# A change to a kernel

A Trainium2 kernel in raw Bass. Each change is traced through the code before it is run; then its result is given, and at the end why.

## The inputs

From the reference program:

~~~python
kernel_name = 'mk_early_fusion_d2_tok_img768_r4_3024fa'
~~~

The reference program's inputs, by name, type and shape:

~~~text
x: float32 [16, 3, 128, 128]
txt: float32 [16, 32, 192]
L0_tok_ln_weight: float32 [3840]
L0_tok_ln_bias: float32 [3840]
L0_tok_proj_weight: float32 [192, 3840]
L0_tok_proj_bias: float32 [192]
L0_attn_W_reduce: float32 [192, 96]
L0_attn_b_reduce: float32 [96]
L0_attn_W_qkv: float32 [96, 288]
L0_attn_b_qkv: float32 [288]
L0_attn_W_proj: float32 [96, 192]
L0_attn_b_proj: float32 [192]
L0_ffn_w_router: float32 [192, 8]
L0_ffn_wi: float32 [8, 192, 768]
L0_ffn_wo: float32 [8, 768, 192]
L1_attn_w_qkv: float32 [576, 192]
L1_attn_w_proj: float32 [192, 192]
L1_attn_b_proj: float32 [192]
L1_ffn_slot_params: float32 [192, 8, 4]
L1_ffn_scale: float32 []
L1_ffn_W_down: float32 [8, 192, 24]
L1_ffn_b_down: float32 [8, 24]
L1_ffn_W_up: float32 [8, 24, 192]
L1_ffn_b_up: float32 [8, 192]
~~~

## The kernel

This version passes the check below. Parts that the changes do not touch are left out, as marked.

~~~python
from contextlib import ExitStack
import concourse.bass as bass
from concourse import mybir
ALU = mybir.AluOpType
ACT = mybir.ActivationFunctionType
F32 = mybir.dt.float32
AX_X = mybir.AxisListType.X
B, C, IMG, PATCH = 16, 3, 128, 16
SIDE = IMG // PATCH
IMG_TOK = SIDE * SIDE
TXT_TOK = 32
N = IMG_TOK + TXT_TOK
D = 192
HD = D // 2
PAIRS = B // 2
# ... lines 16 to 28 left out
E, F = 8, 768
# ... lines 30 to 33 left out
SLOTS = PAIRS * CAP
NS, PS_, HS = 8, 4, 24
NP = NS * PS_
LN_EPS = 1e-5
# ... lines 38 to 40 left out
CONSTS = [("ident", 128), ("ones", 128), ("tri", 96), ("l1mask", 96), ("iota", CAP), ("vmask", 32),
          ("upmask", 2 * NS), ("rev", E), ("mult", KT), ("headmask", GRP)]
# ... lines 43 to 47 left out
def build(nc, xin, xhalo, txt, wtok, wtok2, lnw, lnb, tokbias, consts, wred, bred, wqkv0, bqkv0, wproj0, bproj0,
          wrouter, wi, wo, wq1, wkv1, wproj1, bproj1, slots, lscale, wdown, bdown, wup, bup, out):
    with ExitStack() as ctx:
        def sb(name, shape, dt=F32):
            return ctx.enter_context(nc.sbuf_tensor("sb_" + name, shape, dt))
        sems = {}
        def sem(name):
            if name not in sems:
                sems[name] = ctx.enter_context(nc.semaphore(name))
            return sems[name]
# ... lines 58 to 64 left out
        shared = sb("w_tok_e_out", [128, PAIRS * E // 2, D])
        w_tok = shared[:, 0:W_TILES]
        w_tok2 = sb("w_tok2", [HALO2, D])
        ln_w = sb("ln_w", [128, W_TILES + 1])
        ln_b = sb("ln_b", [128, W_TILES + 1])
        shared2 = sb("tok_xeT", [128, 2 * E * PAIRS * CAP])
        nx = 2 * KT * 128
        x_k = shared2[:, 0:nx].rearrange("k (q t n) -> k q t n", q=2, t=KT)
        x_sq = shared2[:, nx:2 * nx].rearrange("k (q t n) -> k q t n", q=2, t=KT)
        w_eff = shared2[:, 2 * nx:2 * nx + KT * (D + 1)].rearrange("k (t n) -> k t n", t=KT)
        tok_bias = sb("tok_bias", [128, D])
        bias_row = sb("bias_row", [128, D])
# ... lines 77 to 83 stand in the diff
        b_qkv0 = sb("b_qkv0", [C1, 3])
        w_proj0 = sb("w_proj0", [C1, D])
# ... lines 86 to 93 stand in the diff
        xrT = sb("xrT", [C1, 2, 2 * N])
        xr_rep = sb("xr_rep", [C1, 2, 2 * SEGS, GRP, SEG])
        qT = sb("qT", [C1, 2, 2, SEGS, PADSEG])
        k_exp = sb("k_exp", [C1, 2, GRP, 2 * N])
        smax = sb("smax", [128, 2, NGRP, 2 * GRP])
        ssum = sb("ssum", [128, 2, NGRP, 2 * GRP])
        oT = sb("oT", [C1, 2, 2 * N])
        shared4 = sb("hidT_attn", [128, 2 * FT * SLOTS])
        v_exp = shared4[0:GRP * SEG, 0:1536].rearrange("k (q p s c) -> k q p s c", q=2, p=2, s=SEGS)
        prob = shared4[:, 1536:1536 + 1152].rearrange("t (q g p k) -> t q g p k", q=2, g=NGRP, p=2)
        probT = shared4[0:GRP * SEG, 2688:2688 + 1536].rearrange("k (q p g t) -> k q p g t", q=2, p=2, g=NGRP)
        w_router = sb("w_router", [HD, 2, E])
# ... lines 106 to 117 left out
        xeT = shared2[0:HD].rearrange("k (a e g c) -> k a e g c", a=2, e=E, g=PAIRS)
# ... lines 119 to 121 left out
        e_out = shared[:].rearrange("s (g e) d -> s g e d", g=PAIRS)
# ... lines 123 to 136 left out
        slot_s = sb("slot_s", [HD, 6, 2 * PS_])
# ... lines 138 to 144 left out
        soft_st = sb("soft_rows_stat", [N, 12, 4])
# ... lines 146 to 161 left out
        def flip(dst, src):
            rows = src.shape[0]
            return nc.tensor.transpose(dst, src, ident[0:rows, 0:rows])
        block = ctx.enter_context(nc.Block())
        @block.sync
        def _(sp):
# ... lines 168 to 178 left out
            for dst, src in [(w_red[:], wred), (b_red[:], bred), (w_qkv0[:], wqkv0), (b_qkv0[:], bqkv0),
                             (w_proj0[:], wproj0), (b_proj0[:], bproj0.partition_broadcast(N)),
                             (w_router[:], wrouter)]:
                sp.dma_start(dst, src).then_inc(sem("attn0_in"), 16)
            with sp.Fori(1, PAIRS // 2) as i:
# ... lines 184 to 187 left out
            for dst, src in [(w_q1[:], wq1), (w_kv1[:], wkv1), (w_proj1[:], wproj1),
                             (b_proj1[:], bproj1.partition_broadcast(N)), (slot_raw[:], slots),
                             (l_scale[:], lscale.partition_broadcast(HD)), (w_down[:], wdown), (b_down[:], bdown),
                             (w_up[:], wup), (b_up[:], bup)]:
                sp.dma_start(dst, src).then_inc(sem("layer1_in"), 16)
            with sp.Fori(0, E // 2) as i:
                for q in range(2):
                    sp.wait_ge(sem("eo_ps"), i * 4 + 2 * q + 2)
                    sp.dma_start(wi_sl[:, q], wi[bass.ds(i * 2 + q, 1)]).then_inc(sem(f"wexp_in{q}"), 16)
                    sp.dma_start(wo_sl[:, q], wo[bass.ds(i * 2 + q, 1)]).then_inc(sem(f"wexp_in{q}"), 16)
            out_v = out.rearrange("b t d -> t b d")
            for b in range(0, B, 4):
                sp.wait_ge(sem("y_added"), b + 4)
                sp.dma_start(out_v[:, b:b + 4], h[:, b:b + 4]).then_inc(sem("stored"), 16)
# ... lines 202 to 207 stand in the diff
            gp.memset(h_all[:, 0:4], 0.0).then_inc(sem("pads_zero"), 1)
            gp.memset(h_all[:, B + 4:B + 8], 0.0).then_inc(sem("pads_zero"), 1)
# ... lines 210 to 240 stand in the diff
            pe.sem_inc(sem("eo_ps"), 4)
            pe.sem_inc(sem("b_h"), 2)
            pe.wait_ge(sem("lnwb_in"), 32)
            for t in range(W_TILES):
                if t in W_CHUNKS:
                    pe.wait_ge(sem(f"wtok_in{W_CHUNKS.index(t)}"), 16)
                nc.tensor.matmul(PS[:, 0, 0:D], ln_b[:, t:t + 1].to_broadcast([128, 128]), w_tok[:, t],
                                 start=(t == 0), stop=False)
            pe.wait_ge(sem("wtok2_in"), 16)
            nc.tensor.matmul(PS[:, 0, 0:D], ln_b[0:HALO2, W_TILES:W_TILES + 1].to_broadcast([HALO2, 128]), w_tok2[:],
                             start=False, stop=True).then_inc(sem("bias_row_ps"), 1)
            pe.wait_ge(sem("cst_in"), 16)
# ... lines 253 to 258 left out
            with pe.Fori(0, PAIRS // 2) as i:
                for q in range(2):
# ... lines 261 to 267 left out
                    for t in range(KT):
                        rows = 128 if t < KT - 1 else HALO2
                        mm = nc.tensor.matmul(PS[:, 2 + q, 200:201], x_sq[0:rows, q, t], const("mult")[0:rows, t:t + 1],
# ... lines 271 to 292 left out
            with pe.Fori(0, B // 4) as i:
# ... lines 294 to 312 left out
                pe.wait_ge(sem("r_mv"), i * 4 + 4)
# ... lines 314 to 366 left out
            for k, p, terms in [(0, 0, [(tri, first[:, 0])]),
# ... lines 368 to 371 left out
                dst = PS[0:N, 3, (k * 2 + p) * PAIRS * E:(k * 2 + p + 1) * PAIRS * E]
                for j, (lhs, rhs) in enumerate(terms):
                    if (k, p, j) == (1, 0, 2):
                        pe.wait_ge(sem("r_choice"), 2)
                    mm = nc.tensor.matmul(dst, lhs, rhs, start=(j == 0), stop=(j == len(terms) - 1))
            mm.then_inc(sem("r_count_ps"), 1)
            with pe.Fori(0, PAIRS // 2) as i:
# ... lines 379 to 388 left out
            pe.wait_ge(sem("xeT"), 2 * PAIRS + 4)
            with pe.Fori(0, E // 2) as i:
                for q in range(2):
# ... lines 392 to 399 left out
                    for half in range(2):
                        pe.wait_ge(sem("e_out"), i * 8 + 4 * q + 2 * half + 2)
                        for gp_ in range(2):
                            for f in range(FT):
                                if half == 0 and gp_ == 0:
                                    pe.wait_ge(sem("hidT"), i * 2 * FT + q * FT + f + 3)
                                for z in range(2):
                                    g = half * 4 + gp_ * 2 + z
                                    mm = nc.tensor.matmul(PS[64 * z:64 * z + CAP, 2 + half, gp_ * D:(gp_ + 1) * D],
# ... lines 409 to 486 left out
            with pe.Fori(0, LAST) as i:
# ... lines 488 to 563 left out
                if j > 0:
                    soft_hidden(j - 1)
                soft_inputs(j)
            soft_hidden(3)
            pe.wait_ge(sem("s_hidm"), 2)
            for j in range(3):
                slot_outputs(j)
            for b in range(4):
                token_outputs(b)
            pe.wait_ge(sem("s_hidm"), 4)
            slot_outputs(3)
            for b in range(4, B):
# ... lines 576 to 614 stand in the diff
                    nc.scalar.copy(xnT[:, q].rearrange("k a t -> k (a t)"), PS[0:HD, 4 * q + 3, 0:4 * N]
                                   ).then_inc(sem("r_xnT"), 1)
                for q in range(2):
                    act.wait_ge(sem("r_logit_ps"), i * 2 + q + 1)
                    nc.scalar.copy(logits_all[:, bass.ds(i * 4 + 2 * q, 2), :],
                                   PS[0:N, 4 * q + 3, 4 * N:4 * N + 2 * E].rearrange("t (p e) -> t p e", p=2)
                                   ).then_inc(sem("r_logit"), 1)
            with act.Fori(0, B // 4) as i:
                for q in range(2):
                    act.wait_ge(sem("a_xnT_ps"), i * 2 + q + 1)
                    nc.scalar.copy(xnT[:, q].rearrange("k a t -> k (a t)"), PS[0:HD, 4 * q, 0:4 * N]).then_inc(sem("a_xnT"), 1)
                for q in range(2):
                    act.wait_ge(sem("a_xr_ps"), i * 2 + q + 1)
                    nc.scalar.activation(xrT[:, q], PS[0:C1, 4 * q + 1, 0:2 * N], ACT.Identity, bias=b_red[:]
                                         ).then_inc(sem("a_xrT"), 1)
                for q in range(2):
# ... lines 631 to 637 stand in the diff
                                         PS[0:C1, 4 * q, 0:2 * N].rearrange("c (p s t) -> c p s t", p=2, s=SEGS),
                                         ACT.Identity, bias=b_qkv0[:, 0:1]).then_inc(sem("a_qT"), 1)
                for q in range(2):
# ... lines 641 to 647 stand in the diff
                        nc.scalar.copy(probT[:, q, p].rearrange("k g t -> k (g t)"),
                                       PS[0:GRP * SEG, 4 * q + (0 if p else 3), 0:NGRP * 128]).then_inc(sem("a_probT"), 1)
                for q in range(2):
# ... lines 651 to 659 stand in the diff
                for q in range(2):
                    for dh in range(2):
                        act.wait_ge(sem("disp_ps"), i * 4 + 2 * q + dh + 5)
# ... lines 663 to 670 stand in the diff
                        act.wait_ge(sem("hid_ps"), i * 2 * FT + q * FT + f + 1)
                        if f == 0:
                            act.wait_ge(sem("eo_ps"), i * 4 + 2 * q + 2)
                        nc.scalar.activation(hidT[:, q, f], PS[:, f % 2, 0:SLOTS], ACT.Relu).then_inc(sem("hidT"), 1)
            def drain_comb(i):
                for q in range(2):
                    for p in range(2):
# ... lines 678 to 686 stand in the diff
                    nc.scalar.copy(xnT[:, q].rearrange("k a t -> k (a t)"), PS[0:HD, 4 * q + 3, 0:4 * N]
                                   ).then_inc(sem("b_xnT"), 1)
            def drain_keys(i):
                for q in range(2):
                    for p in range(2):
                        act.wait_ge(sem("b_kv"), i * 4 + 2 * q + p + 1)
                        nc.scalar.activation(abs_k[:, q, p], PS[0:N, 4 * q + p, 0:D], ACT.Abs).then_inc(sem("b_absk"), 1)
                    act.wait_ge(sem("b_q_ps"), i * 2 + q + 1)
                    nc.scalar.copy(q1T[:, q].rearrange("k a t -> k (a t)"), PS[0:HD, 4 * q + 2, 0:4 * N]).then_inc(sem("b_q1T"), 1)
            def drain_outputs(i):
                for q in range(2):
# ... lines 698 to 706 stand in the diff
                    act.wait_ge(sem("s_xt_ps"), j)
                nc.scalar.copy(dsp[:], PS[0:N, 5, 0:128]).then_inc(sem("s_dsp"), 1)
                act.wait_ge(sem("s_cmbT_ps"), j + 1)
                nc.scalar.copy(cmbT[:, j], PS[:, 6, 0:N]).then_inc(sem("s_cmbT"), 1)
            def soft_drain_inputs(j):
                act.wait_ge(sem("s_xt_ps"), j + 1)
# ... lines 713 to 738 stand in the diff
                if j > 1:
                    act.wait_ge(sem("s_dsp_ps"), j - 1)
                nc.scalar.activation(dspT[:, j % 2], PS[:, 4, 0:N], ACT.Exp, bias=d_st[:, 0:1],
                                     accum_out=d_st[:, 1:2]).then_inc(sem("s_dexp"), 1)
                act.wait_ge(sem("s_csub"), j + 1)
                nc.scalar.activation(cmb[:, j % 2], cmb[:, j % 2], ACT.Exp).then_inc(sem("s_cexp"), 1)
                if j > 0:
                    soft_drain_inputs(j - 1)
            def soft_gelu(part):
                a, b = DONE[part]
                act.wait_ge(sem("s_hid_ps"), b)
                for mh in range(2):
                    nc.scalar.activation(hidS[:, mh, a * 128:b * 128], PS[0:HD, (1, 7)[mh], a * 128:b * 128], ACT.Gelu,
                                         bias=b_down[:, mh:mh + 1]).then_inc(sem("s_gelu"), 1)
            soft_drain(3)
            soft_gelu(0)
            soft_drain_inputs(3)
# ... lines 756 to 772 stand in the diff
            for t in range(KT - 1):
                shifts = range(5 * t, 5 * t + 5) if t < KT_IN else range(5 * t, 5 * t + 1)
                for k in shifts:
                    if k > 0 and k in W_CHUNKS:
                        ve.wait_ge(sem(f"wtok_in{W_CHUNKS.index(k)}"), 16)
                    dst = w_eff[:, t, 0:D]
                    if k == shifts[0]:
                        ins = ve.tensor_scalar(dst, w_tok[:, k], ln_w[:, k:k + 1], None, ALU.mult)
                    else:
                        ve.wait_ge(sem("fold"), n)
                        ins = ve.scalar_tensor_tensor(dst, w_tok[:, k], ln_w[:, k:k + 1], dst, ALU.mult, ALU.add)
                    if k == shifts[-1]:
                        ins.then_inc(sem("w_eff"), 1)
                    else:
                        ins.then_inc(sem("fold"), 1)
                        n += 1
            ve.wait_ge(sem("wtok2_in"), 16)
            ve.tensor_scalar(w_eff[0:HALO2, KT - 1, 0:D], w_tok2[:], ln_w[0:HALO2, W_TILES:W_TILES + 1], None,
                             ALU.mult).then_inc(sem("w_eff"), 1)
            ve.wait_ge(sem("bias_row_ps"), 1)
            ve.wait_ge(sem("tokbias_in"), 16)
            ve.tensor_tensor(bias_row[:], PS[:, 0, 0:D], tok_bias[:], ALU.add).then_inc(sem("bias_row"), 1)
            ve.wait_ge(sem("col_sum_ps"), 1)
            ve.tensor_copy(col_sum[:], PS[:, 1, 0:D]).then_inc(sem("bias_row"), 1)
# ... lines 797 to 803 stand in the diff
                    ve.tensor_scalar(st[:, 0:1], ps[:, D:D + 1], -1.0 / PATCH_DIM, None, ALU.mult).then_inc(sem("tok_m"), 1)
                    ve.tensor_scalar(st[:, 1:2], ps[:, 200:201], 1.0 / PATCH_DIM, None, ALU.mult).then_inc(sem("tok_m"), 1)
                    ve.wait_ge(sem("tok_m"), i * 6 + q * 3 + 2)
                    ve.tensor_tensor(st[:, 2:3], st[:, 0:1], st[:, 0:1], ALU.mult).then_inc(sem("tok_m"), 1)
                    ve.wait_ge(sem("tok_m"), i * 6 + q * 3 + 3)
# ... lines 809 to 816 stand in the diff
                        ve.scalar_tensor_tensor(h[0:IMG_TOK, bass.ds(i * 4 + 2 * q + p, 1), :].rearrange("t b d -> t (b d)"),
                                                tok_mid[rows], st[rows, 9:10], bias_row[rows], ALU.mult, ALU.add
                                                ).then_inc(sem("h_tok"), 1)
            def moments(i, np_, name, base, per, at=4):
                stand(ve)
                for p in range(np_):
                    ve.bn_stats(stat6[:, p], h_all[:, bass.ds(i * np_ + (at + p), 1), :].rearrange("t b d -> t (b d)")
                                ).then_inc(sem("stat6"), 1)
                for p in range(np_):
                    ve.wait_ge(sem("stat6"), i * per + (base + p + 1))
                    stand(ve)
                    ve.bn_aggr(mv[:, p], stat6[:, p]).then_inc(sem(name + "_mv"), 1)
            def normalize(i, np_, name, dst, scale, at=4):
# ... lines 830 to 846 stand in the diff
            hm = const("headmask", C1).unsqueeze(2).to_broadcast([C1, GRP, 2 * N])
# ... lines 848 to 861 stand in the diff
                route_moments(i)
                for q in range(2):
                    ve.wait_ge(sem("a_qk_ps"), i * 2 + q + 1)
                    ve.scalar_tensor_tensor(k_exp[:, q], PS[0:C1, 4 * q, 2 * N:4 * N].unsqueeze(1).to_broadcast([C1, GRP, 2 * N]),
                                            b_qkv0[:, 1:2], hm, ALU.add, ALU.mult).then_inc(sem("a_kexp"), 1)
                route_norm(i)
                for q in range(2):
                    for p in range(2):
                        ve.wait_ge(sem("a_v_ps"), i * 4 + 2 * q + p + 1)
                        ve.tensor_tensor(v_exp[:, q, p].rearrange("k s (g c) -> k (s g) c", g=NGRP),
                                         PS[0:GRP * SEG, 4 * q + 2 + p, 0:SEGS * C1].rearrange("k (a c) -> k a c", c=32),
                                         vm.unsqueeze(1).to_broadcast([GRP * SEG, SEGS * NGRP, 32]), ALU.mult
# ... lines 874 to 883 left out
                for q in range(2):
                    pr = prob[:, q].rearrange("q g p (h k) -> q g (p h) k", k=SEG)
                    ve.wait_ge(sem("a_exp"), i * 2 + q + 1)
                    ve.tensor_reduce(ssum[:, q], pr, AX_X, ALU.add).then_inc(sem("a_sum"), 1)
# ... lines 888 to 890 left out
                    ve.tensor_tensor(pr, pr, ssum[:, q].unsqueeze(3).to_broadcast(every_key), ALU.mult
                                     ).then_inc(sem("a_prob"), 1)
                ve.wait_ge(sem("a_xnT_ps"), i * 2 + 2)
                norm_rest(i + 1)
                for q in range(2):
                    ve.wait_ge(sem("a_proj_ps"), i * 2 + q + 1)
                    ve.wait_ge(sem("h_biased"), i * 4 + 4)
                    hp = h[:, bass.ds(i * 4 + 2 * q, 2), :]
                    ve.tensor_tensor(hp, hp, PS[0:N, 4 * q + 2, 0:2 * D].rearrange("t (p d) -> t p d", p=2), ALU.add
                                     ).then_inc(sem("a_h"), 1)
                ve.wait_ge(sem("r_kept"), i + 1)
                ve.wait_ge(sem("r_xnT_ps"), i * 2 + 2)
# ... lines 903 to 909 stand in the diff
            def then(ins):
                step[0] += 1
                ins.then_inc(sem("r_step"), 1)
                ve.wait_ge(sem("r_step"), step[0])
            rev = const("rev", N).unsqueeze(1).to_broadcast([N, B, E])
            ve.wait_ge(sem("r_logit"), PAIRS + 2)
            then(ve.tensor_reduce(r_top[:, 0], logits[:], AX_X, ALU.max))
            ve.tensor_tensor(r_e[:, 0], logits[:], wide(r_top[:, 0]), ALU.subtract).then_inc(sem("r_shift"), 1)
            def pick(src, best, tmp, dst):
                then(ve.tensor_tensor(tmp, src, wide(best), ALU.is_equal))
                then(ve.tensor_tensor(tmp, tmp, rev, ALU.mult))
                then(ve.tensor_reduce(r_top[:, 1], tmp, AX_X, ALU.max))
                return ve.tensor_tensor(dst, tmp, wide(r_top[:, 1]), ALU.is_equal)
            pick(logits[:], r_top[:, 0], r_e[:, 5], r_e[:, 2]).then_inc(sem("r_first"), 1)
            ve.wait_ge(sem("r_first"), 1)
            then(ve.scalar_tensor_tensor(r_e[:, 3], r_e[:, 2], -3e38, logits[:], ALU.mult, ALU.add))
# ... lines 926 to 929 left out
            then(ve.tensor_reduce(r_top[:, 3], r_e[:, 1], AX_X, ALU.add))
            then(ve.reciprocal(r_top[:, 4], r_top[:, 3]))
            then(ve.tensor_tensor(r_e[:, 0], r_e[:, 1], wide(r_top[:, 4]), ALU.mult))
            then(ve.tensor_tensor(r_e[:, 5], r_e[:, 2], r_e[:, 4], ALU.add))
            then(ve.tensor_tensor(gate_of[:], r_e[:, 0], r_e[:, 5], ALU.mult))
            ve.wait_ge(sem("r_count_ps"), 1)
            count = PS[0:N, 3, 0:4 * PAIRS * E].rearrange("t (k p g e) -> t k g p e", k=2, p=2, g=PAIRS)
            four = lambda x: x.rearrange("t (g p) e -> t g p e", p=2)
            then(ve.tensor_tensor(four(r_e[:, 0]), four(r_e[:, 2]), count[:, 0], ALU.mult))
            then(ve.tensor_tensor(four(r_e[:, 1]), four(r_e[:, 4]), count[:, 1], ALU.mult))
            then(ve.scalar_tensor_tensor(slot_of[:], r_e[:, 0], -1.0, r_e[:, 1], ALU.add, ALU.add))
            iota = const("iota", N).unsqueeze(1).to_broadcast([N, E, CAP])
            def place(b):
                return slot_of[:, bass.ds(b, 1), :].rearrange("t b e -> t (b e)").unsqueeze(2).to_broadcast([N, E, CAP])
            with ve.Fori(0, PAIRS // 2) as i:
                for q in range(2):
                    ve.wait_ge(sem("disp_ps"), i * 4 + 2 * q + 2)
                    for p in range(2):
                        ve.tensor_tensor(onehot[:, q, p].rearrange("t (e c) -> t e c", e=E), iota,
                                         place(i * 4 + (2 * q + p)), ALU.is_equal).then_inc(sem("onehot"), 1)
            ve.wait_ge(sem("layer1_in"), 16 * 10)
            ve.tensor_tensor(slot_sq[:], slot_raw[:], slot_raw[:], ALU.mult).then_inc(sem("slot_step"), 1)
            ve.wait_ge(sem("slot_step"), 1)
            ve.tensor_reduce(slot_s[:, 3].rearrange("k (a s) -> k a s", a=2),
# ... lines 954 to 961 stand in the diff
            ve.wait_ge(sem("slot_step"), 4)
            ve.reciprocal(slot_s[:, 2], slot_s[:, 1]).then_inc(sem("slot_step"), 1)
            ve.wait_ge(sem("slot_step"), 5)
            ve.tensor_scalar(slot_s[:, 5], slot_s[:, 2], l_scale[:], None, ALU.mult).then_inc(sem("slot_step"), 1)
            ve.wait_ge(sem("slot_step"), 6)
            for a in range(2):
                ve.tensor_tensor(slot_n[:, a].rearrange("k (n s) -> k n s", n=NS),
                                 slot_raw[:, a].rearrange("k (n s) -> k n s", n=NS),
                                 slot_s[:, 5, a * PS_:(a + 1) * PS_].unsqueeze(1).to_broadcast([HD, NS, PS_]), ALU.mult
                                 ).then_inc(sem("slot_n"), 1)
            ve.wait_ge(sem("pads_zero"), 5)
            def build_comb(i):
                for q in range(2):
                    for p in range(2):
# ... lines 976 to 980 left out
                        ve.tensor_tensor(cm, cm, g, ALU.mult).then_inc(sem("comb"), 1)
            build_comb(0)
            ve.wait_ge(sem("pads_zero"), 4)
            with ve.Fori(0, E // 2) as i:
                for q in range(2):
                    for half in range(2):
                        ve.wait_ge(sem("eo_ps"), i * 4 + 2 * q + half + 5)
                        for z in range(2):
                            ve.tensor_copy(
                                e_out[64 * q:64 * q + CAP, half * 4 + z:half * 4 + z + 3:2, bass.ds(i, 1)].rearrange("s g e d -> s g (e d)"),
                                PS[64 * z:64 * z + CAP, 2 + half, 0:2 * D].rearrange("s (g d) -> s g d", g=2)
                            ).then_inc(sem("e_out"), 1)
            ve.wait_ge(sem("layer1_in"), 16 * 10)
            l1m = const("l1mask", HD)
            ve.wait_ge(sem("pads_zero"), 5)
            def add_combined(i):
                for q in range(2):
                    ve.wait_ge(sem("moe_ps"), i * 2 + q + 1)
                    hp = h[:, bass.ds(i * 4 + 2 * q, 2), :]
                    ve.tensor_tensor(hp, hp, PS[0:N, 4 * q + 2, 0:2 * D].rearrange("t (p d) -> t p d", p=2), ALU.add
# ... lines 1001 to 1008 stand in the diff
                    for p in range(2):
                        ve.wait_ge(sem("b_kv_ps"), i * 4 + 2 * q + p + 1)
                        ve.tensor_copy(kv1[:, q, p], PS[0:N, 4 * q + p, 0:2 * D]).then_inc(sem("b_kv"), 1)
                for q in range(2):
                    dn = den[:, q]
                    c = i * 12 + 6 * q
                    ve.wait_ge(sem("b_q1T"), i * 2 + q + 1)
                    for mh in range(2):
                        ve.tensor_reduce(dn[:, 0].rearrange("k (p a) -> k a p", a=2)[:, mh],
                                         q1T[:, q, mh].rearrange("k (p t) -> k p t", p=2), AX_X, ALU.add,
                                         apply_absolute_value=True).then_inc(sem("b_den"), 1)
# ... lines 1020 to 1027 left out
                    ve.tensor_tensor(dn[:, 5], dn[:, 3], dn[:, 4], ALU.mult).then_inc(sem("b_den"), 1)
                    ve.wait_ge(sem("b_den"), c + 6)
                    for p in range(2):
                        for mh in range(2):
                            j = p * 2 + mh
                            ve.scalar_tensor_tensor(kv_bd[:, q, p, mh], PS[0:HD, 4 * q + 3, j * HD:(j + 1) * HD],
                                                    dn[:, 5, j:j + 1], l1m, ALU.mult, ALU.mult).then_inc(sem("b_kvbd"), 1)
            def add_projected(i):
                for q in range(2):
                    ve.wait_ge(sem("b_proj_ps"), i * 2 + q + 1)
                    ve.wait_ge(sem("h_biased"), i * 4 + (B + 4))
                    hp = h[:, bass.ds(i * 4 + 2 * q, 2), :]
                    ve.tensor_tensor(hp, hp, PS[0:N, 4 * q + 1, 0:2 * D].rearrange("t (p d) -> t p d", p=2), ALU.add
                                     ).then_inc(sem("b_h"), 1)
            def soft_rows(j):
                ve.wait_ge(sem("b_h"), 2 * j + 4)
                moments(j, 4, "s", 3 * B + 8, 4)
                ve.wait_ge(sem("s_mv"), j * 4 + 4)
# ... lines 1046 to 1054 stand in the diff
                tick(ve.tensor_tensor(soft_st[:, 6], mv[:, :, 1], soft_st[:, 3], ALU.mult), 1)
                tick(ve.scalar_tensor_tensor(soft_st[:, 7], soft_st[:, 6], float(D) ** 0.5, soft_st[:, 2], ALU.mult, ALU.mult), 2)
                tick(ve.tensor_scalar(soft_st[:, 8], soft_st[:, 7], L2_EPS, None, ALU.add), 3)
                tick(ve.reciprocal(soft_st[:, 9], soft_st[:, 8]), 4)
                tick(ve.tensor_tensor(soft_st[:, 10], soft_st[:, 9], soft_st[:, 2], ALU.mult), 5)
                normalize(j, 4, "s_xs", xs[:, j], soft_st[:, 10])
            def soft_weights(j):
                log = PS[0:N, 0, 0:4 * NP].rearrange("t (p n) -> t p n", p=4)
                ve.wait_ge(sem("s_log_ps"), j + 1)
                ve.tensor_reduce(c_st[:, 0], log, AX_X, ALU.max).then_inc(sem("s_soft"), 1)
                ve.wait_ge(sem("s_soft"), j * 4 + 1)
                if j > 1:
                    ve.wait_ge(sem("s_cmbT_ps"), j - 1)
                ve.tensor_tensor(cmb[:, j % 2], log, c_st[:, 0].unsqueeze(2).to_broadcast([N, 4, NP]), ALU.subtract
                                 ).then_inc(sem("s_csub"), 1)
                ve.wait_ge(sem("s_logT_ps"), j + 1)
                ve.tensor_reduce(d_st[:, 0:1], PS[:, 4, 0:N], AX_X, ALU.max, negate=True).then_inc(sem("s_dmax"), 1)
                ve.wait_ge(sem("s_dexp"), j + 1)
                ve.reciprocal(d_st[:, 2:3], d_st[:, 1:2]).then_inc(sem("s_soft"), 1)
                ve.wait_ge(sem("s_soft"), j * 4 + 2)
                ve.tensor_scalar(dspT[:, j % 2], dspT[:, j % 2], d_st[:, 2:3], None, ALU.mult).then_inc(sem("s_dspT"), 1)
                ve.wait_ge(sem("s_cexp"), j + 1)
                ve.tensor_reduce(c_st[:, 1], cmb[:, j % 2], AX_X, ALU.add).then_inc(sem("s_soft"), 1)
                ve.wait_ge(sem("s_soft"), j * 4 + 3)
                ve.reciprocal(c_st[:, 2], c_st[:, 1]).then_inc(sem("s_soft"), 1)
                ve.wait_ge(sem("s_soft"), j * 4 + 4)
# ... lines 1081 to 1087 stand in the diff
                build_comb(i + 1)
                linear_middle(i)
                add_combined(i + 1)
                add_projected(i)
            soft_rows(0)
            linear_middle(LAST)
            soft_rows(1)
            add_projected(LAST)
            for j in range(4):
                soft_weights(j)
                if j < 2:
                    soft_rows(j + 2)
            upm = const("upmask", HD)
            def keep_own(part):
                a, b = DONE[part]
                for mh in range(2):
# ... lines 1104 to 1106 left out
                    ve.tensor_tensor(hv, hv, own, ALU.mult).then_inc(sem("s_hidm"), 1)
            def add_up_bias(j):
                ve.wait_ge(sem("s_yt_ps"), j + 1)
                ve.tensor_tensor(y_t[:, j], PS[:, 2 + j % 2, 0:D], b_up[:], ALU.add).then_inc(sem("s_yt"), 1)
            def add_soft(b):
                ve.wait_ge(sem("s_y_ps"), b + 1)
                ve.tensor_tensor(h[:, b], h[:, b], PS[0:N, Y_BANK[b % 4], 0:D], ALU.add).then_inc(sem("y_added"), 1)
# ... lines 1114 to 1122 left out
def constants():
# ... lines 1124 to 1140 left out
    c["mult"] = m.T
    c["headmask"] = ((r[:C1, None] % 32) // HDIM0 == r[None, :GRP])
    out = np.zeros((128, CONST_W), np.float32)
    for name, (a, w) in CONST_AT.items():
        out[:c[name].shape[0], a:a + w] = c[name]
# ... lines 1146 to 1149 left out
def kernel(**inputs):
# ... lines 1151 to 1162 left out
    xin = allk[:(KT - 1) * 128].reshape(KT - 1, 128, PAIRS, 128).transpose(2, 1, 0, 3)
    xhalo = allk[(KT - 1) * 128:].reshape(HALO2, PAIRS, 128).transpose(1, 0, 2)
    def fold(t):
        t = t.reshape(-1, P, P, 5, C).transpose(3, 4, 1, 2, 0)
        win = np.zeros((5, C, P + 2, P + 2, t.shape[-1]), np.float32)
# ... lines 1168 to 1202 left out
    for name, a in arrays.items():
        a = np.ascontiguousarray(a)
        feeds[f"in_{name}"] = a
        args[name] = nc.dram_tensor(f"in_{name}", a.shape, F32, kind="ExternalInput").ap()
# ... lines 1207 to 1210 left out
~~~

## The check

Each version is built for the chip and then run in the instruction-level simulator with its race detector on. The run must end, and the outputs must be finite and agree with the reference within bounds. A version can fail by a data race, a semaphore race, a deadlock, NaN or inf, wrong values, a read of memory that it has not written, or a refusal by the build. The simulator fills memory that was never written with NaN and refuses most reads of bytes that still belong to an earlier tile.

## Change 1, to the kernel above

~~~diff
--- before.py
+++ after.py
@@ -77,7 +77,6 @@
         col_sum = sb("col_sum", [128, D])
         tok_stat = sb("tok_stat", [128, 16])
         tok_mid = sb("tok_mid", [128, D])
-        eps_col = sb("eps_col", [128, 2])
         w_red = sb("w_red", [HD, 2, C1])
         b_red = sb("b_red", [C1, 1])
         w_qkv0 = sb("w_qkv0", [C1, 3 * C1])
@@ -86,8 +85,8 @@
         b_proj0 = sb("b_proj0", [N, D])
         stat6 = sb("stat6", [N, 4, 6])
         mv = sb("mv", [N, 4, 2])
-        rs_tmp = sb("rs_tmp", [128, 8, 4])
         rs = sb("rs", [128, 4])
+        rs_half = sb("rs_half", [128, 2, 8])
         xn = sb("xn", [N, 4, D])
         xnr = sb("xnr", [N, 4, D])
         xnT = sb("xnT", [HD, 2, 2, 2 * N])
@@ -202,6 +201,18 @@
             sp.wait_ge(sem("stored"), 16 * (B // 4))
         @block.gpsimd
         def _(gp):
+            def rsqrt(dst, var, eps, ready, count, done, n):
+                gp.wait_ge(sem(ready), count)
+                gp.tensor_scalar(dst, var, eps, None, ALU.add).then_inc(sem("rs_var"), 1)
+                gp.wait_ge(sem("rs_var"), n)
+                half = rs_half[0:dst.shape[0], 0, 0:dst.shape[1]] if len(dst.shape) == 2 else rs_half[0:dst.shape[0], :, 0:4]
+                gp.tensor_tensor(dst, dst, half, ALU.pow).then_inc(sem(done), 1)
+            gp.memset(rs_half[:], -0.5).then_inc(sem("eps_ready"), 1)
+            gp.wait_ge(sem("eps_ready"), 1)
+            st = tok_stat
+            def token_rsqrt(i, ahead):
+                for q in range(2):
+                    rsqrt(st[:, 9:10], st[:, 3:4], LN_EPS, "tok_var", i * 2 + q + 1, "tok_rs", i * 2 + (q + 1 + ahead))
             gp.wait_ge(sem("cst_in"), 16)
             gp.tensor_copy(w_eff[:, :, D], const("mult")).then_inc(sem("mult_ready"), 1)
             gp.memset(qT[:], 0.0).then_inc(sem("pads_zero"), 1)
@@ -210,31 +221,43 @@
             gp.wait_ge(sem("w_eff"), KT)
             gp.wait_ge(sem("bias_row_ps"), 1)
             gp.memset(shared[:], 0.0).then_inc(sem("pads_zero"), 1)
+            for i in range(PAIRS // 2 - 1):
+                token_rsqrt(i, 0)
+            rsqrt(rs[0:N], mv[:, :, 1], LN_EPS, "a_mv", 4, "a_rs", PAIRS - 1)
+            token_rsqrt(PAIRS // 2 - 1, 1)
+            NA = PAIRS + 1
             gp.wait_ge(sem("attn0_in"), 16 * 7)
             def keep_normalized(i):
                 gp.wait_ge(sem("r_xn"), i * 4 + 4)
                 gp.tensor_copy(xn2_all[:, bass.ds(i * 4, 4), :], xnr[:]).then_inc(sem("r_kept"), 1)
-            with gp.Fori(0, B // 4) as i:
+            for i in range(B // 4):
+                rsqrt(rs[0:N], mv[:, :, 1], LN_EPS, "r_mv", i * 4 + 4, "r_rs", i * 2 + (NA + 1))
                 gp.wait_ge(sem("a_xn"), i * 4 + 4)
                 for p in range(4):
                     hp = h_all[:, bass.ds(i * 4 + (4 + p), 1), :]
                     gp.tensor_tensor(hp, hp, b_proj0[:].unsqueeze(1), ALU.add).then_inc(sem("h_biased"), 1)
                 keep_normalized(i)
+                rsqrt(rs[0:N], mv[:, :, 1], LN_EPS, "a_mv", i * 4 + 8, "a_rs", i * 2 + (NA + 2))
+            rsqrt(rs[0:N], mv[:, :, 1], LN_EPS, "r_mv", B + 4, "r_rs", NA + B // 2 + 1)
             keep_normalized(B // 4)
-            with gp.Fori(0, PAIRS // 2) as i:
+            for i in range(PAIRS // 2):
                 for q in range(2):
                     gp.wait_ge(sem("disp_ps"), i * 4 + 2 * q + 2)
                     if q == 0:
                         gp.wait_ge(sem("r_kept"), B // 4 + 1)
                     gp.tensor_copy(x_disp[:, q], xn2[:, bass.ds(i * 4 + 2 * q, 2), :]).then_inc(sem("xdisp"), 1)
             gp.wait_ge(sem("layer1_in"), 16 * 10)
+            rsqrt(slot_s[:, 4], slot_s[:, 0], 0.0, "slot_ss", 1, "slot_rs", NA + B // 2 + 2)
             gp.wait_ge(sem("xeT"), 2 * PAIRS + 4)
             gp.memset(shared3[:], 0.0).then_inc(sem("pads_zero"), 1)
-            with gp.Fori(0, B // 4) as i:
+            for i in range(B // 4):
+                rsqrt(rs[0:N], mv[:, :, 1], LN_EPS, "b_mv", i * 4 + 4, "b_rs", i + (NA + B // 2 + 3))
                 gp.wait_ge(sem("b_xn"), i * 4 + 4)
                 for p in range(4):
                     hp = h[:, bass.ds(i * 4 + p, 1), :]
                     gp.tensor_tensor(hp, hp, b_proj1[:].unsqueeze(1), ALU.add).then_inc(sem("h_biased"), 1)
+            for j in range(4):
+                rsqrt(soft_st[:, 2:4], soft_st[:, 0:2], 0.0, "s_var", 2 * j + 2, "s_rs", NA + B // 2 + 2 + B // 4 + j + 1)
         @block.tensor
         def _(pe):
             pe.sem_inc(sem("disp_ps"), 4)
@@ -576,39 +599,18 @@
                 token_outputs(b)
         @block.scalar
         def _(act):
-            def rsqrt_seed(var, tmp, dst, eps, done):
-                nc.scalar.activation(tmp, var, ACT.Ln, bias=eps).then_inc(sem("act_ln"), 1)
-                act.wait_ge(sem("act_ln"), done)
-                return nc.scalar.activation(dst, tmp, ACT.Exp, scale=-0.5)
             act.sem_inc(sem("xeT"), 4)
             act.sem_inc(sem("hidT"), 2)
-            eps = eps_col[:, 0:1]
             act.preload_act_table_set("natural_log_exp_and_others")
-            act.wait_ge(sem("eps_ready"), 2)
-            def square_and_seed(i, ahead):
+            def square(i):
                 for q in range(2):
                     act.wait_ge(sem(f"x_in{q}"), i * 32 + 32)
                     nc.scalar.activation(x_sq[:, q, 0:KT - 1], x_k[:, q, 0:KT - 1], ACT.Square)
                     nc.scalar.activation(x_sq[0:HALO2, q, KT - 1], x_k[0:HALO2, q, KT - 1], ACT.Square).then_inc(sem("x_sq"), 1)
-                    act.wait_ge(sem("tok_var"), i * 2 + q + 1)
-                    rsqrt_seed(tok_stat[:, 3:4], tok_stat[:, 4:5], tok_stat[:, 5:6], eps,
-                               i * 2 + (q + 1 + ahead)).then_inc(sem("tok_seed"), 1)
-            with act.Fori(0, PAIRS // 2 - 1) as i:
-                square_and_seed(i, 0)
-            act.wait_ge(sem("a_mv"), 4)
-            rsqrt_seed(mv[:, :, 1], rs_tmp[0:N, 0], rs_tmp[0:N, 1], eps[0:N], PAIRS - 1).then_inc(sem("a_seed"), 1)
-            square_and_seed(PAIRS // 2 - 1, 1)
-            LN0 = PAIRS
+            with act.Fori(0, PAIRS // 2) as i:
+                square(i)
             act.wait_ge(sem("attn0_in"), 16 * 7)
             act.wait_ge(sem("pads_zero"), 4)
-            def norm_seed(i):
-                act.wait_ge(sem("a_mv"), i * 4 + 4)
-                rsqrt_seed(mv[:, :, 1], rs_tmp[0:N, 0], rs_tmp[0:N, 1], eps[0:N],
-                           i * 2 + LN0 + 1).then_inc(sem("a_seed"), 1)
-            def route_seed(i):
-                act.wait_ge(sem("r_mv"), i * 4 + 4)
-                rsqrt_seed(mv[:, :, 1], rs_tmp[0:N, 0], rs_tmp[0:N, 1], eps[0:N],
-                           i * 2 + LN0 + 2).then_inc(sem("r_seed"), 1)
             def route_drain(i):
                 for q in range(2):
                     act.wait_ge(sem("r_xnT_ps"), i * 2 + q + 1)
@@ -631,7 +633,6 @@
                     nc.scalar.activation(xr_rep[:, q], PS[0:C1, 4 * q + 1, 0:2 * N].rearrange("c (a t) -> c a t", t=SEG)
                                          .unsqueeze(2).to_broadcast([C1, 2 * SEGS, GRP, SEG]), ACT.Identity, bias=b_red[:]
                                          ).then_inc(sem("a_xrT"), 1)
-                route_seed(i)
                 for q in range(2):
                     act.wait_ge(sem("a_kexp"), i * 2 + q + 1)
                     nc.scalar.activation(qT[:, q, :, :, 0:SEG],
@@ -641,7 +642,6 @@
                     act.wait_ge(sem("a_sub"), i * 2 + q + 1)
                     nc.scalar.activation(prob[:, q], prob[:, q], ACT.Exp, scale=SCALE0).then_inc(sem("a_exp"), 1)
                 route_drain(i)
-                norm_seed(i + 1)
                 for q in range(2):
                     for p in range(2):
                         act.wait_ge(sem("a_probT_ps"), i * 4 + 2 * q + p + 1)
@@ -651,9 +651,7 @@
                     act.wait_ge(sem("a_oT_ps"), i * 2 + q + 1)
                     nc.scalar.activation(oT[:, q], PS[0:C1, 4 * q + 1, 0:2 * N], ACT.Identity, bias=b_qkv0[:, 2:3]
                                          ).then_inc(sem("a_oT"), 1)
-            route_seed(B // 4)
             route_drain(B // 4)
-            LN1 = LN0 + 2 * (B // 4) + 3
             act.wait_ge(sem("r_shift"), 1)
             nc.scalar.activation(r_e[:, 1], r_e[:, 0], ACT.Exp).then_inc(sem("r_exp"), 1)
             with act.Fori(0, PAIRS // 2) as i:
@@ -663,8 +661,6 @@
                         nc.scalar.copy(xeT[:, dh, :, bass.ds(i * 2 + q, 1)].rearrange("k e g c -> k e (g c)"),
                                        PS[0:HD, 4 + 2 * q + dh, 0:E * CAP].rearrange("k (e c) -> k e c", e=E)
                                        ).then_inc(sem("xeT"), 1)
-            act.wait_ge(sem("slot_ss"), 1)
-            rsqrt_seed(slot_s[:, 0], slot_s[:, 1], slot_s[:, 2], 0.0, LN1).then_inc(sem("slot_seed"), 1)
             with act.Fori(0, E // 2) as i:
                 for q in range(2):
                     for f in range(FT):
@@ -678,9 +674,6 @@
                         act.wait_ge(sem("combT_ps"), i * 4 + 2 * q + p + 1)
                         nc.scalar.copy(combT[:, q, p].rearrange("s e t -> s (e t)"), PS[:, 4 * q + p, 0:E // 2 * N]
                                        ).then_inc(sem("combT"), 1)
-            def linear_seed(i):
-                act.wait_ge(sem("b_mv"), i * 4 + 4)
-                rsqrt_seed(mv[:, :, 1], rs_tmp[0:N, 0], rs_tmp[0:N, 1], eps[0:N], i + LN1 + 1).then_inc(sem("b_seed"), 1)
             def drain_inputs(i):
                 for q in range(2):
                     act.wait_ge(sem("b_xnT_ps"), i * 2 + q + 1)
@@ -698,9 +691,6 @@
                     act.wait_ge(sem("b_oT_ps"), i * 2 + q + 1)
                     nc.scalar.copy(o1T[:, q].rearrange("k p a t -> k (p a t)"), PS[0:HD, 4 * q, 0:4 * N]
                                    ).then_inc(sem("b_o1T"), 1)
-            def soft_seed(j):
-                act.wait_ge(sem("s_var"), 2 * j + 2)
-                rsqrt_seed(soft_st[:, 0:2], soft_st[:, 2:4], soft_st[:, 4:6], 0.0, LN2 + j + 1).then_inc(sem("s_seed"), 1)
             def soft_drain(j):
                 act.wait_ge(sem("s_dsp_ps"), j + 1)
                 if j > 0:
@@ -713,26 +703,19 @@
                 nc.scalar.copy(x_tT[:, :, j * 128:(j + 1) * 128], PS[0:HD, 5, 128:384].rearrange("k (a s) -> k a s", a=2)
                                ).then_inc(sem("s_xtT"), 1)
             LAST = B // 4 - 1
-            LN2 = LN1 + B // 4
             drain_comb(0)
-            linear_seed(0)
             with act.Fori(0, LAST) as i:
                 drain_inputs(i)
                 drain_keys(i)
                 drain_comb(i + 1)
                 drain_outputs(i)
-                linear_seed(i + 1)
             drain_inputs(LAST)
-            soft_seed(0)
             drain_keys(LAST)
             drain_outputs(LAST)
-            soft_seed(1)
             for j in range(4):
                 act.wait_ge(sem("s_xsT_ps"), j + 1)
                 for kh in range(2):
                     nc.scalar.copy(xsT[:, kh], PS[0:HD, 2 + kh, 0:4 * N]).then_inc(sem("s_xsT"), 1)
-                if 0 < j < 3:
-                    soft_seed(j + 1)
                 if j > 0:
                     soft_drain(j - 1)
                 act.wait_ge(sem("s_dmax"), j + 1)
@@ -756,17 +739,7 @@
             soft_gelu(1)
         @block.vector
         def _(ve):
-            def refine(var, eps, seed, t, dst, base, per, i, k):
-                def tick(ins, j):
-                    ins.then_inc(sem("dve_newton"), 1)
-                    ve.wait_ge(sem("dve_newton"), i * (4 * per) + (base + 4 * k + j))
-                tick(ve.scalar_tensor_tensor(t[0], var, eps, seed, ALU.add, ALU.mult), 1)
-                tick(ve.tensor_tensor(t[1], t[0], seed, ALU.mult), 2)
-                tick(ve.tensor_scalar(t[2], t[1], -0.5, 1.5, ALU.mult, ALU.add), 3)
-                tick(ve.tensor_tensor(dst, t[2], seed, ALU.mult), 4)
             ve.sem_inc(sem("e_out"), 4)
-            ve.memset(eps_col[:, 0:1], LN_EPS).then_inc(sem("eps_ready"), 1)
-            ve.memset(eps_col[:, 1:2], 0.0).then_inc(sem("eps_ready"), 1)
             ve.wait_ge(sem("lnwb_in"), 32)
             ve.wait_ge(sem("wtok_in0"), 16)
             n = 0
@@ -797,7 +770,7 @@
             ve.wait_ge(sem("bias_row"), 2)
             ve.sem_inc(sem("tok_mid"), 2)
             st = tok_stat
-            def tokens(i, done):
+            def tokens(i):
                 for q in range(2):
                     ps = PS[:, 2 + q]
                     ve.wait_ge(sem("tok_ps"), i * 2 + q + 1)
@@ -809,8 +782,7 @@
                     ve.tensor_tensor(st[:, 3:4], st[:, 1:2], st[:, 2:3], ALU.subtract).then_inc(sem("tok_var"), 1)
                     ve.scalar_tensor_tensor(tok_mid[:], col_sum[:], st[:, 0:1], ps[:, 0:D], ALU.mult, ALU.add
                                             ).then_inc(sem("tok_mid"), 1)
-                    ve.wait_ge(sem("tok_seed"), i * 2 + q + 1)
-                    refine(st[:, 3:4], LN_EPS, st[:, 5:6], [st[:, 6:7], st[:, 7:8], st[:, 8:9]], st[:, 9:10], done, 2, i, q)
+                    ve.wait_ge(sem("tok_rs"), i * 2 + q + 1)
                     ve.wait_ge(sem("tok_mid"), i * 2 + q + 3)
                     for p in range(2):
                         rows = slice(p * IMG_TOK, (p + 1) * IMG_TOK)
@@ -830,17 +802,14 @@
                 for p in range(np_):
                     ve.tensor_scalar(dst[:, p], h_all[:, bass.ds(i * np_ + (at + p), 1), :].rearrange("t b d -> t (b d)"),
                                      mv[:, p, 0:1], scale[0:N, p:p + 1], ALU.subtract, ALU.mult).then_inc(sem(name), 1)
-            tmp4 = [rs_tmp[0:N, 2], rs_tmp[0:N, 3], rs_tmp[0:N, 4]]
             with ve.Fori(0, PAIRS // 2 - 1) as i:
-                tokens(i, 0)
+                tokens(i)
             ve.wait_ge(sem("txt_in"), 16)
             ve.wait_ge(sem("h_tok"), 4)
             moments(0, 4, "a", 0, 8)
-            ve.wait_ge(sem("a_seed"), 1)
-            refine(mv[:, :, 1], LN_EPS, rs_tmp[0:N, 1], tmp4, rs[0:N], 4 * (PAIRS - 2), 0, 0, 0)
+            ve.wait_ge(sem("a_rs"), 1)
             normalize(0, 4, "a_xn", xn, rs)
-            tokens(PAIRS // 2 - 1, 4)
-            NW0 = 4 * PAIRS
+            tokens(PAIRS // 2 - 1)
             ve.wait_ge(sem("cst_in"), 16)
             ve.wait_ge(sem("h_tok"), B)
             ve.wait_ge(sem("attn0_in"), 16 * 7)
@@ -848,14 +817,12 @@
             vm = const("vmask", GRP * SEG)
             every_key = [128, NGRP, 2 * GRP, SEG]
             def norm_rest(i):
-                ve.wait_ge(sem("a_seed"), i + 1)
-                refine(mv[:, :, 1], LN_EPS, rs_tmp[0:N, 1], tmp4, rs[0:N], NW0, 2, i, 0)
+                ve.wait_ge(sem("a_rs"), i + 1)
                 normalize(i, 4, "a_xn", xn, rs)
             def route_moments(i):
                 moments(i, 4, "r", 4, 8, at=0)
             def route_norm(i):
-                ve.wait_ge(sem("r_seed"), i + 1)
-                refine(mv[:, :, 1], LN_EPS, rs_tmp[0:N, 1], tmp4, rs[0:N], NW0, 2, i, 1)
+                ve.wait_ge(sem("r_rs"), i + 1)
                 normalize(i, 4, "r_xn", xnr, rs, at=0)
             ve.wait_ge(sem("pads_zero"), 4)
             with ve.Fori(0, B // 4) as i:
@@ -903,7 +870,6 @@
                 ve.wait_ge(sem("a_h"), i * 2 + 2)
             route_moments(B // 4)
             route_norm(B // 4)
-            NW1 = NW0 + 8 * (B // 4) + 12
             def wide(x):
                 return x.unsqueeze(2).to_broadcast([N, B, E])
             step = [0]
@@ -954,8 +920,7 @@
                              slot_sq[:].rearrange("k a (n s) -> k a s n", n=NS), AX_X, ALU.add).then_inc(sem("slot_step"), 1)
             ve.wait_ge(sem("slot_step"), 2)
             ve.tensor_scalar(slot_s[:, 0], slot_s[:, 3], TINY, None, ALU.max).then_inc(sem("slot_ss"), 1)
-            ve.wait_ge(sem("slot_seed"), 1)
-            refine(slot_s[:, 0], 0.0, slot_s[:, 2], [slot_s[:, 4], slot_s[:, 5], slot_s[:, 1]], slot_s[:, 4], NW1 - 4, 0, 0, 0)
+            ve.wait_ge(sem("slot_rs"), 1)
             ve.tensor_tensor(slot_s[:, 5], slot_s[:, 3], slot_s[:, 4], ALU.mult).then_inc(sem("slot_step"), 1)
             ve.wait_ge(sem("slot_step"), 3)
             ve.tensor_scalar(slot_s[:, 1], slot_s[:, 5], L2_EPS, None, ALU.add).then_inc(sem("slot_step"), 1)
@@ -1001,8 +966,7 @@
                                      ).then_inc(sem("moe_h"), 1)
                 ve.wait_ge(sem("moe_h"), i * 2 + 2)
                 moments(i, 4, "b", 2 * B + 8, 4)
-                ve.wait_ge(sem("b_seed"), i + 1)
-                refine(mv[:, :, 1], LN_EPS, rs_tmp[0:N, 1], tmp4, rs[0:N], NW1, 1, i, 0)
+                ve.wait_ge(sem("b_rs"), i + 1)
                 normalize(i, 4, "b_xn", xn, rs)
             def linear_middle(i):
                 for q in range(2):
@@ -1046,9 +1010,7 @@
                 ve.tensor_scalar(soft_st[:, 0], mv[:, :, 1], LN_EPS, None, ALU.add).then_inc(sem("s_var"), 1)
                 ve.tensor_scalar(soft_st[:, 1], mv[:, :, 1], TINY, None, ALU.max).then_inc(sem("s_var"), 1)
                 ve.wait_ge(sem("s_var"), 2 * j + 2)
-                ve.wait_ge(sem("s_seed"), j + 1)
-                refine(soft_st[:, 0:2], 0.0, soft_st[:, 4:6],
-                       [soft_st[:, 6:8], soft_st[:, 8:10], soft_st[:, 10:12]], soft_st[:, 2:4], NW2, 1, j, 0)
+                ve.wait_ge(sem("s_rs"), j + 1)
                 def tick(ins, k):
                     ins.then_inc(sem("s_scale"), 1)
                     ve.wait_ge(sem("s_scale"), j * 5 + k)
@@ -1081,7 +1043,6 @@
                 ve.tensor_tensor(cmb[:, j % 2], cmb[:, j % 2], c_st[:, 2].unsqueeze(2).to_broadcast([N, 4, NP]), ALU.mult
                                  ).then_inc(sem("s_cmb"), 1)
             LAST = B // 4 - 1
-            NW2 = NW1 + 4 * (B // 4)
             add_combined(0)
             with ve.Fori(0, LAST) as i:
                 ve.wait_ge(sem("combT_ps"), i * 4 + 4)
~~~

### Trace

1. Hunks, in order.
- `eps_col` and `rs_tmp` (136 bytes per partition) go; `rs_half` [128,2,8] (64 bytes) arrives.
- GpSimd gains `rsqrt`, the `rs_half` memset on `eps_ready`, and calls that increment `rs_var`, `tok_rs`, `a_rs`, `r_rs`, `slot_rs`, `b_rs`, `s_rs`. Its four `Fori` loops become Python loops.
- ScalarE loses every `rsqrt_seed` call with its waits on `tok_var`, `a_mv`, `r_mv`, `slot_ss`, `b_mv`, `s_var`. The squares become one loop of four trips.
- VectorE loses `refine`, the `eps_col` memsets and the `NW` bases. Its `*_seed` waits become `*_rs` waits.

2. Does each wait on `rs_var` have the right number? PAIRS=8, B=16, and each call increments once.
- Tokens i=0..2 give `i*2+q+1` = 1..6. The first `a_rs` uses PAIRS-1 = 7. Tokens i=3 with ahead 1 give 8, 9. NA = 9.
- Attention loop: i=0 gives 10 and 11, i=1 gives 12 and 13, i=3 gives 16 and 17. The final `r_rs` is 9+8+1 = 18, slot 19.
- The b loop gives i+20 = 20..23. Soft gives 9+8+2+4+j+1 = 24..27.
The sequence 1..27 has no gap, and one engine both increments and waits, so no foreign increment can meet a wait.

3. Are the operands of `rsqrt` well shaped and written?
- `st[:, 9:10]` [128,1] takes `rs_half[0:128,0,0:1]`; `rs[0:N]` [96,4] takes `[0:96,0,0:4]`; `slot_s[:,4]` [96,8] takes `[0:96,0,0:8]`; `soft_st[:,2:4]` [96,2,4] takes `[0:96,:,0:4]`. All match.
- `gp.memset(rs_half[:], -0.5)` fills it, and `gp.wait_ge(sem("eps_ready"), 1)` precedes every use.
- All operands are SBUF, as GpSimd needs. Whether Pool accepts `ALU.pow` in `tensor_tensor` is not stated in the Trainium skill; that stays a small build risk.
- The sum written to `dst` is read back only after the `rs_var` wait, and each core works its own partitions.

4. Does the arithmetic stay the same? LayerNorm sites compute (var+1e-5)^-0.5, what seed plus Newton approximated. For slots, `slot_s[:,0]` is max(sum, TINY) with eps 0, and column 4 is then multiplied by column 3 as before. For soft rows, column 0 already holds var+LN_EPS and column 1 max(var, TINY). Results go to columns 2:4, which the `tick` lines read; columns 6..10 are written there before use. Values hold.

5. Can the token phase deadlock? GpSimd issues `mult_ready`, pads, the `shared` memset, then tokens 0..2, `a_rs`, tokens 3. VectorE does `tokens(0..2)`, `moments(0)`, `wait a_rs 1`, `normalize`, `tokens(3)`: the same order. The memset waits on `w_eff` and `bias_row_ps`, both produced before any token. `tok_rs` reaches 8, matching `i*2+q+1` at i=3, q=1.

6. Does the attention phase deadlock? For trip i GpSimd does r_rs(`r_mv` 4i+4), waits `a_xn` 4i+4, adds bias, keeps (`r_xn` 4i+4), then a_rs(`a_mv` 4i+8). VectorE does `route_moments(i)`, `route_norm(i)` (`r_rs` i+1), `norm_rest(i+1)` (`a_rs` i+2), then waits `h_biased` 4i+4.
- i=0: r_rs=1, bias 4, kept 1, a_rs=2. i=2: r_rs=3, a_rs=4. i=3: r_rs=4, a_rs=5 at `a_mv` 20.
- After the loop `r_mv` B+4 = 20 gives r_rs=5 for `route_norm(4)`.
The call that issues the "a" moments of i+1 stands in left-out lines; the old code's `a_mv` (i+1)*4+4 is the same number.

7. Slot, b and soft order: VectorE's `slot_ss` follows the onehot loop, which waits on `disp_ps`; GpSimd has already issued all `xdisp` copies. Its shared3 memset comes after `slot_rs`, and VectorE's `pads_zero` 5 wait comes after reading `slot_rs`. In the b loop `add_combined(i+1)` needs b_rs i+2, preceded on GpSimd only by bias i, which needs `b_xn` 4i+4. `add_projected(3)` needs `h_biased` 32, and b_rs reaches 4 first. `soft_rows(0..3)` matches j=0..3. No cycle.

8. Can GpSimd overwrite `rs` while VectorE still reads it? For r_rs(i) the previous reader is the "a" normalize, and `a_xn` is waited for only afterwards. The gate is `r_mv`, raised by `bn_aggr` instructions issued later on VectorE, behind a `stat6` wait. The skill's PSUM page calls the VectorE queue strict FIFO and the VectorE page says the next op does not start until the pipe empties unless it is not held; the reads are several instructions old by then. a_rs(i) stands behind `r_xn`, b_rs behind earlier `b_xn`. For `st[:,9:10]` the next `tok_var` comes after three waited `tok_m` steps that follow the old reads.

9. Who protects what VectorE rewrites? `mv` and `st[:,3]` are read by the add on GpSimd, which finishes before the pow that raises `*_rs`; VectorE waits for that before its next `bn_aggr` or `tok_var`.

10. Did the removed `tok_var` wait on ScalarE guard `x_sq`? Square(i+1,q) now waits only for `x_in{q}` at i*32+64. The reload of `x_k` must itself wait until TensorE and ScalarE are done with trip i; its wait stands in left-out lines (184 to 187). The `x_sq` matmuls visibly assign the last `mm` of the q, so a reload gated on that group's end also closes `x_sq`. This is the largest remaining exposure.

11. Other removed ScalarE waits: `probT` still waits `a_probT_ps`, `qT` waits `a_kexp`, `xeT` and `hidT` wait `disp_ps` and `hid_ps`, `combT` waits `combT_ps` with `drain_inputs` between, and `xsT` waits `s_xsT_ps` after `s_dmax`. Each keeps a producer wait of its own. No printed line still waits on a `*_seed` semaphore, `act_ln` or `dve_newton`.

12. Weighing: no certain fault. The riskiest new access is the unguarded rewrite of `x_sq`, closed through `act.wait_ge(sem(f"x_in{q}"), i * 32 + 32)` if the reload follows the matmuls; next comes the cross-engine write of `rs`, closed by `r_mv`. If it failed, a data race would be likeliest, then a refusal of `pow`. The forecast is a pass.

Verdict before the run: it passes the check (chance of passing: 83 in 100).

### Result

The version passed the check. It also gave the right result on a Trainium2 chip.

## Why change 1 passed

A near version produced NaN or inf:

~~~text
NonfiniteError: sb_rs has 96 nonfinite elements, 100%
~~~

From that version to this one (the hunks that bear on the fault; 4 others are left out):

~~~diff
--- before.py
+++ after.py
@@ -202,13 +202,16 @@
         @block.gpsimd
         def _(gp):
-            def rsqrt(dst, var, eps, ready, count, done):
+            def rsqrt(dst, var, eps, ready, count, done, n):
                 gp.wait_ge(sem(ready), count)
-                gp.tensor_tensor(dst, var, (rs_half[0:dst.shape[0], 0, 0:dst.shape[1]] if len(dst.shape) == 2 else rs_half[0:dst.shape[0], :, 0:4]), ALU.pow).then_inc(sem(done), 1)
+                gp.tensor_scalar(dst, var, eps, None, ALU.add).then_inc(sem("rs_var"), 1)
+                gp.wait_ge(sem("rs_var"), n)
+                half = rs_half[0:dst.shape[0], 0, 0:dst.shape[1]] if len(dst.shape) == 2 else rs_half[0:dst.shape[0], :, 0:4]
+                gp.tensor_tensor(dst, dst, half, ALU.pow).then_inc(sem(done), 1)
             gp.memset(rs_half[:], -0.5).then_inc(sem("eps_ready"), 1)
             gp.wait_ge(sem("eps_ready"), 1)
             st = tok_stat
-            def token_rsqrt(i):
-                for q in range(2):
-                    rsqrt(st[:, 9:10], st[:, 3:4], LN_EPS, "tok_var", i * 2 + q + 1, "tok_rs")
+            def token_rsqrt(i, ahead):
+                for q in range(2):
+                    rsqrt(st[:, 9:10], st[:, 3:4], LN_EPS, "tok_var", i * 2 + q + 1, "tok_rs", i * 2 + (q + 1 + ahead))
             gp.wait_ge(sem("cst_in"), 16)
             gp.tensor_copy(w_eff[:, :, D], const("mult")).then_inc(sem("mult_ready"), 1)
~~~

The place that could most easily have broken is the first router pass on zeros. GpSimd fills `h_all[:, 0:4]` with `gp.memset(h_all[:, 0:4], 0.0)`, and `route_moments(0)` calls `moments(i, 4, "r", 4, 8, at=0)`, which reads those four blocks. Their variance is 0 in all 96 rows.

In the near version `rsqrt` takes `eps` but never uses it: it raises `var` straight to -0.5, and 0 to that power is inf. `normalize` then reads `scale[0:N, p:p+1]`, 96 elements, which fits "sb_rs has 96 nonfinite elements, 100%". The message names no instruction, so the pair is likely the first `r_rs` call and its `normalize`.

In this version `gp.tensor_scalar(dst, var, eps, None, ALU.add)` makes the base 1e-5, and `gp.wait_ge(sem("rs_var"), n)` orders the sum before the `pow`, so `rs` is finite, about 316, and the pad rows normalize to 0. The older kernel was protected by `bias=eps` in the `Ln` seed and the `eps` term in `refine`. The slot and soft calls pass 0.0, but their inputs already carry `TINY` or `LN_EPS`. The rule comes from the code and the arithmetic; the message, which names only `sb_rs` and the count, agrees with it.

The trace in hindsight. The forecast was right. Step 4 came nearest to the decisive point: it wrote "(var+1e-5)^-0.5" and the floors of the slot and soft inputs, but never asked whether a variance is exactly 0, as in the zeroed pads. Step 2's sequence 1 to 27 recounts correctly and keeps each sum ahead of its `pow`.

Step 1 is false in "Its four `Fori` loops become Python loops": the change turns three GpSimd `Fori` loops into Python loops.

Step 10 rested on left-out lines 184 to 187, and step 6 in part on left-out lines. The result settles the doubt of step 3: `ALU.pow` on GpSimd builds and gives right values on the chip. The simulator reported no race at the rewrite of `x_sq` that step 10 feared; the lines that order it are not printed.

To carry over. When a reciprocal square root is rewritten as a power, check that the epsilon is really added, and find the zero-filled padding blocks whose variance reaches it.
